# A change to a kernel

A Trainium2 kernel in raw Bass. Each change is traced through the code before it is run; then its result is given, and at the end why.

## The inputs

From the reference program:

~~~python
kernel_name = 'mk_flamingo_gated_d1_seqx_r8_2be15c'
~~~

The reference program's inputs, by name, type and shape:

~~~text
x: float32 [8, 128, 128]
ctx_1024: float32 [8, 128, 128]
g_xattn: float32 [1]
g_ffn: float32 [1]
L0_xattn_Wq: float32 [128, 128]
L0_xattn_bq: float32 [128]
L0_xattn_Wkv: float32 [128, 256]
L0_xattn_bkv: float32 [256]
L0_xattn_Wout: float32 [128, 128]
L0_xattn_bout: float32 [128]
L0_ffn_Wg: float32 [8, 128]
L0_ffn_W1: float32 [8, 512, 128]
L0_ffn_b1: float32 [8, 512]
L0_ffn_Wo: float32 [128, 256]
L0_ffn_bo: float32 [128]
~~~

## The kernel

This version passes the check below. Parts that the changes do not touch are left out, as marked.

~~~python
import concourse.bass as bass
from concourse import mybir
from contextlib import ExitStack
def flamingo_gated_block(nc, x, cT, pack1, wqkv, pack2, w1t, w1s, out):
    fp32, fp32r, u32 = mybir.dt.float32, mybir.dt.float32r, mybir.dt.uint32
    ALU, ACT, AX = mybir.AluOpType, mybir.ActivationFunctionType, mybir.AxisListType
    P, T, D = x.shape
    NH = 16
    HD = D // NH
    HG = 4
    GP = P // HG
    SCALE = float(HD) ** -0.5
    _, NE, H2 = w1t.shape
    HH = H2 // 2
    LN_EPS, TOP_EPS = 1e-5, 1e-9
    PAIRS = NE // 2
    VB = 265
    es = ExitStack()
    with es:
        def sb(name, shape, dt=fp32):
            return es.enter_context(nc.sbuf_tensor(name, shape, dt))
# ... lines 22 to 30 left out
        ident = pk1[:, 0:128]
        bqc, bkc, bvc = pk1[:, 129:130], pk1[:, 130:131], pk1[:, 131:132]
        gates = pk1[:, 132:134]
        wout = pk2[:, 0:128]
# ... lines 35 to 42 left out
        tanh_g = sb("tanh_g", [P, 2])
        wqs = sb("wqs", [D, D])
        bqs = sb("bqs", [D, 1])
        bvl = sb("bvl", [D, P])
        wout_t = sb("wout_t", [D, D])
        woT = sb("woT", [P, 2, D])
        wgc = sb("wgc", [D, NE])
        wg_hi = sb("wg_hi", [D, NE], fp32r)
        wg_lo = sb("wg_lo", [D, NE], fp32r)
# ... lines 52 to 63 left out
        q_stack = sb("q_stack", [P, HG, T, P], fp32r)
        k_stack = sb("k_stack", [P, HG, T, P], fp32r)
# ... lines 66 to 69 left out
        o_sb = sb("o_sb", [P, 2, 2 * P])
# ... lines 71 to 73 left out
        x1 = xs
        stats2 = sb("stats2", [P, T, 6])
        mv2 = sb("mv2", [P, T, 2])
        var2 = sb("var2", [P, T])
# ... lines 78 to 90 stand in the diff
        r2 = sb("r2", [P, RB])
        w2 = sb("w2", [P, RB, 2])
        eq8 = sb("eq8", [P, 2, RB, NE])
        comb = sb("comb", [P, T, NE])
        scomb = sb("scomb", [P, T])
        table = sb("table", [P, 1])
# ... lines 97 to 99 left out
        gl = sb("gl", [P, NE - 1, HH])
        gacc = sb("gacc", [P, 2, HH])
        gsum = sb("gsum", [P, 2, HH])
        gb = sb("gb", [P, HH])
        bo_share = sb("bo_share", [P, RB, D])
        gT = sb("gT", [P, 2, 2, P])
# ... lines 106 to 111 stand in the diff
        out_stored = [sem(f"out_stored{n}") for n in range(2)]
        row_loaded = [sem(f"row_loaded{n}") for n in range(2)]
# ... lines 114 to 116 left out
        pack2_loaded = sem("pack2_loaded")
# ... lines 118 to 130 left out
        pe_xn2_turned = sem("pe_xn2_turned")
        pe_logits = sem("pe_logits")
# ... lines 133 to 135 left out
        act_tanh = sem("act_tanh")
        act_k_ones = sem("act_k_ones")
        act_xT = sem("act_xT")
        act_q_high = sem("act_q_high")
        act_k_high = sem("act_k_high")
        act_v = sem("act_v")
        act_max_row = sem("act_max_row")
        act_probs = sem("act_probs")
        act_values = sem("act_values")
        act_attended = sem("act_attended")
        act_x_high = sem("act_x_high")
        act_logits = sem("act_logits")
        act_router_exp = sem("act_router_exp")
# ... lines 149 to 151 left out
        act_gated = sem("act_gated")
# ... lines 153 to 159 left out
        dve_k_low = sem("dve_k_low")
        dve_out_weights = sem("dve_out_weights")
# ... lines 162 to 164 left out
        dve_maxima = sem("dve_maxima")
# ... lines 166 to 173 left out
        dve_result = sem("dve_result")
        pool_constants = sem("pool_constants")
        pool_q_zeroed = sem("pool_q_zeroed")
        pool_v_zeroed = sem("pool_v_zeroed")
# ... lines 178 to 192 left out
        def on(t):
            return 0 <= t < T
# ... lines 195 to 198 left out
        def v_slot(t, half, k):
            cells = v_pad[:, :, :].rearrange("p b c -> p (b c)")
# ... lines 201 to 226 stand in the diff
            sp.dma_start(wproj[:, :], wqkv).then_inc(wqkv_loaded, 16)
            sp.dma_start(pk1[:, :], pack1).then_inc(pack1_loaded, 16)
            sp.dma_start(xs[:, 2:4], x[:, 2:4]).then_inc(x_loaded[1], 16)
            sp.dma_start(xs[:, 4:8], x[:, 4:8]).then_inc(x_loaded[2], 16)
            sp.dma_start(pk2[:, :], pack2).then_inc(pack2_loaded, 16)
# ... lines 232 to 253 left out
            def maxima_stacked(t):
                sp.wait_ge(act_max_row, t + 1)
                sp.dma_start(q_stack[3:128:32, :, t, :].bitcast(fp32),
                             max_row[:, t % 2, :].bitcast(fp32)).then_inc(row_loaded[t % 2], 16)
            w1_in(0)
            keys_stacked(0)
            queries_stacked(0)
            keys_stacked(1)
# ... lines 262 to 269 stand in the diff
                if t < 4:
                    w1_in(t)
            for t in range(T):
                sp.wait_ge(dve_result, t + 1)
# ... lines 274 to 277 left out
        def _(pool):
# ... lines 279 to 319 left out
            def second_norm(t):
                pool.wait_ge(dve_variance2, t + 1)
                nc.gpsimd.tensor_tensor(rstd2[:, t:t + 1], var2[:, t:t + 1], half_pow[:, 0:1],
                                        ALU.pow).then_inc(pool_rstd2, 1)
                pool.wait_ge(pool_rstd2, t + 1)
                if t == 0:
                    pool.wait_ge(pool_constants, 3)
                if t >= 2:
                    pool.wait_ge(pe_xn2_turned, t - 1)
                nc.gpsimd.tensor_scalar(xn2[:, t % 2, 0:D - 1], x1[:, t, 0:D - 1], mv2[:, t, 0:1], rstd2[:, t:t + 1],
                                        ALU.subtract, ALU.mult).then_inc(pool_xn2, 1)
            def expert_added(t, e):
                pool.wait_ge(dve_gated, NE * t + e + 1)
                if e > 1:
# ... lines 334 to 339 stand in the diff
                if b:
                    pool.wait_ge(pool_bias_residual, 2 * b)
                nc.gpsimd.tensor_tensor(bo_share[:, 0:t1 - t0, :], rep(bob_t[:, :], t1 - t0),
                                        bc(scomb[:, t0:t1], D), ALU.mult).then_inc(pool_bias_residual, 1)
# ... lines 344 to 350 stand in the diff
                                            ALU.add).then_inc(pool_residual, 1)
                if on(i - 2):
                    second_norm(i - 2)
                if 0 <= i < NE - 2:
                    w1_centred(i + 2)
# ... lines 356 to 375 stand in the diff
            act.dma_start(cts[:, 0:4], cT[:, 0:4]).then_inc(ctx_loaded[0], 16)
            act.dma_start(cts[:, 4:T], cT[:, 4:T]).then_inc(ctx_loaded[1], 16)
            def keys_high(n):
                t0, t1 = BATCH[n]
                act.wait_ge(pe_k_projected, n + 1)
                nc.scalar.activation(flat(k_hi[:, t0:t1, :]), ps[:, KB[n], 0:(t1 - t0) * P], ACT.Identity,
                                     bias=bkc).then_inc(act_k_high, 1)
            def inputs_turned(n):
                t0, t1 = BATCH[n]
                act.wait_ge(pe_xn_turned, n + 1)
                nc.scalar.copy(flat(xT[:, t0:t1, :]), ps[:, XB, 0:(t1 - t0) * P]).then_inc(act_xT, 1)
            def queries_high(n):
                t0, t1 = BATCH[n]
                act.wait_ge(pe_q_projected, n + 1)
                nc.scalar.activation(flat(q_hi[:, t0:t1, :]), ps[:, QB, 0:(t1 - t0) * P], ACT.Identity,
                                     bias=bqs[:, :]).then_inc(act_q_high, 1)
            def values_in(n):
                t0, t1 = BATCH[n]
                act.wait_ge(pe_v_projected, n + 1)
                nb = 2 * (t1 - t0)
                nc.scalar.copy(v_heads(2 * t0, nb)[:, :, :, 0:HD],
                               ps[:, VPB[n], 0:(t1 - t0) * P].rearrange("p (b k c) -> p b k c", b=nb,
                                                                       c=HD)).then_inc(act_v, 1)
            def exp(t, half):
                act.wait_ge(pe_scores, 2 * t + half + 1)
                if t >= 2:
                    act.wait_ge(pe_values, 2 * (t - 2) + half + 1)
                nc.scalar.activation(probs[:, t % 2, half, :, :], ps[:, SCB:SCB + 2, :], ACT.Exp).then_inc(act_probs, 1)
            def values_out(t):
# ... lines 405 to 417 stand in the diff
                    act.wait_ge(row_loaded[t % 2], 16 * (t // 2))
                nc.scalar.copy(max_row[:, t % 2, :], ps[0:NH, TMB, 0:P]).then_inc(act_max_row, 1)
            def attended_out(t):
                act.wait_ge(pe_attended_turned, t + 1)
                if t >= 2:
                    act.wait_ge(pe_attention_out, t - 1)
# ... lines 424 to 434 stand in the diff
            def sigmoid(n):
                if n >= 3:
                    act.wait_ge(dve_gated, 2 * (n - 2))
                b = pair_bank(n)
                if n < HALF_FORM:
                    act.wait_ge(pe_hidden, n + 1)
                    nc.scalar.activation(sig[:, n % 3, :, :], ps[:, b:b + 2, HH:H2], ACT.Tanh,
                                         scale=0.5).then_inc(act_half_sigmoids, 1)
                    act.wait_ge(act_half_sigmoids, n + 1)
                    nc.scalar.activation(sig[:, n % 3, :, :], sig[:, n % 3, :, :], ACT.Copy, bias=0.5,
                                         scale=0.5).then_inc(act_sigmoids, 1)
                    return
                for k, e in enumerate(((0, 2),) if n < LAST else ((0, 1), (1, 2))):
                    act.wait_ge(pe_hidden, n + 1 + k)
                    nc.scalar.activation(sig[:, n % 3, e[0]:e[1], :], ps[:, b + e[0]:b + e[1], HH:H2],
                                         ACT.Sigmoid).then_inc(act_sigmoids, 1)
            def hidden_out(t):
# ... lines 452 to 458 stand in the diff
                    last = nc.scalar.activation(flat(k_stack[:, g, t0:t1, :]), idle[:, 0:(t1 - t0) * P], ACT.Copy,
                                                bias=1.0)
                last.then_inc(act_k_ones, 1)
# ... lines 462 to 465 left out
            nc.scalar.activation(tanh_g[:, :], gates, ACT.Tanh).then_inc(act_tanh, 1)
# ... lines 467 to 469 left out
            queries_high(0)
            act.wait_ge(dve_v_zeroed, 1)
            keys_high(1)
            values_in(0)
            inputs_turned(1)
# ... lines 475 to 505 stand in the diff
                if on(i - 3):
# ... lines 507 to 522 stand in the diff
            chain = [0]
            def link(ins):
                chain[0] += 1
                ins.then_inc(dve_chain, 1)
                dve.wait_ge(dve_chain, chain[0])
            def statistics(n):
                tiles = range(*BATCH[n])
                dve.wait_ge(x_loaded[n], 16)
                for t in tiles:
                    last = nc.vector.bn_stats(stats[:, t, :], xs[:, t, :])
                link(last)
                for t in tiles:
                    last = nc.vector.bn_aggr(mv[:, t, :], stats[:, t, :])
# ... lines 536 to 541 left out
            def keys_low(n):
                t0, t1 = BATCH[n]
                dve.wait_ge(act_k_high, n + 1)
                nc.vector.scalar_tensor_tensor(flat(k_lo[:, t0:t1, :]), ps[:, KB[n], 0:(t1 - t0) * P], bkc,
                                               flat(k_hi[:, t0:t1, :]).bitcast(fp32), ALU.add,
                                               ALU.subtract).then_inc(dve_k_low, 1)
            def queries_low(n):
                t0, t1 = BATCH[n]
                dve.wait_ge(act_q_high, n + 1)
                nc.vector.scalar_tensor_tensor(flat(q_lo[:, t0:t1, :]), ps[:, QB, 0:(t1 - t0) * P], bqs[:, :],
                                               flat(q_hi[:, t0:t1, :]).bitcast(fp32), ALU.add,
# ... lines 553 to 564 stand in the diff
                o = ps[:, ATB, 0:2 * P].rearrange("p (k c) -> p k c", c=GP)[:, :, 0:2 * (HD + 1)].rearrange(
                    "p k (h c) -> p k h c", h=2)
# ... lines 567 to 569 left out
                link(nc.vector.reciprocal(rd, o[:, :, :, HD]))
                nc.vector.tensor_tensor(att[:, t % 2, :].rearrange("p (k h c) -> p k h c", h=2, c=HD),
                                        o[:, :, :, 0:HD], rd.unsqueeze(3).to_broadcast([P, NH // 2, 2, HD]),
                                        ALU.mult).then_inc(dve_attended, 1)
            def residual(t):
                dve.wait_ge(pe_attention_out, t + 1)
                if t == 0:
                    dve.wait_ge(pool_residual, 1)
                nc.vector.tensor_tensor(x1[:, t, :], ps[:, ATB, 0:D], x1[:, t, :], ALU.add).then_inc(dve_x1, 1)
                dve.wait_ge(dve_x1, t + 1)
                link(nc.vector.bn_stats(stats2[:, t, :], x1[:, t, :]))
                link(nc.vector.bn_aggr(mv2[:, t, :], stats2[:, t, :]))
                nc.vector.tensor_scalar(var2[:, t:t + 1], mv2[:, t, 1:2], LN_EPS, None,
# ... lines 583 to 589 stand in the diff
                n = t1 - t0
                for k in stages:
                    if k > 0:
                        dve.wait_ge(dve_routed, ROUTE_STAGES * b + k)
                    if k == 0:
                        dve.wait_ge(act_logits, t1)
                        for m in range(n):
                            last = nc.vector.max(top8[:, m, :], lg[:, t0 + m, :])
                    elif k == 1:
                        for m in range(n):
                            nc.vector.max_index(idx8[:, m, :], top8[:, m, :], lg[:, t0 + m, :])
                        last = nc.vector.tensor_tensor(dif8[:, 0:n, :], top8[:, 0:n, :], bc(top8[:, 0:n, 0], 8),
# ... lines 602 to 607 stand in the diff
                    elif k == 3:
                        for c in range(2):
                            nc.vector.tensor_tensor(eq8[:, c, 0:n, :], rep(iota8, n), bc(idxf[:, 0:n, c], NE),
                                                    ALU.is_equal)
                        last = nc.vector.scalar_tensor_tensor(den2[:, 0:n], sum8[:, 0:n], TOP_EPS, s2[:, 0:n],
                                                              ALU.mult, ALU.add)
                    elif k == 4:
                        last = nc.vector.reciprocal(r2[:, 0:n], den2[:, 0:n])
                    elif k == 5:
                        last = nc.vector.tensor_tensor(w2[:, 0:n, :], exp8[:, 0:n, 0:2], bc(r2[:, 0:n], 2), ALU.mult)
                    elif k == 6:
                        nc.vector.tensor_tensor(scomb[:, t0:t1], w2[:, 0:n, 0], w2[:, 0:n, 1], ALU.add)
                        for c in range(2):
                            last = nc.vector.tensor_tensor(eq8[:, c, 0:n, :], eq8[:, c, 0:n, :],
                                                           bc(w2[:, 0:n, c], NE), ALU.mult)
                    else:
                        last = nc.vector.tensor_tensor(comb[:, t0:t1, :], eq8[:, 0, 0:n, :], eq8[:, 1, 0:n, :],
# ... lines 625 to 655 left out
            def experts_sum(t):
                if t >= 2:
                    dve.wait_ge(pe_gated_turned, t - 1)
                if t < T - 1:
                    dve.wait_ge(dve_part_sums, t + 1)
                    dve.wait_ge(pool_experts_added, (NE - 3) * (t + 1))
                    nc.vector.tensor_tensor(gsum[:, t % 2, :], gb[:, :], gacc[:, t % 2, :],
                                            ALU.add).then_inc(dve_gated_sums, 1)
                else:
                    dve.wait_ge(dve_part_sums, T + 1)
                    link(nc.vector.tensor_tensor(gb[:, :], gb[:, :], gl[:, NE - 3, :], ALU.add))
                    dve.wait_ge(dve_gated, NE * T)
                    nc.vector.tensor_tensor(gsum[:, t % 2, :], gb[:, :], gl[:, NE - 2, :],
                                            ALU.add).then_inc(dve_gated_sums, 1)
            def result(t):
                dve.wait_ge(pool_bias_residual, 2 * (route_of(t) + 1))
# ... lines 672 to 678 stand in the diff
            dve.wait_ge(wqkv_loaded, 16)
            nc.vector.tensor_scalar(wqs[:, :], wproj[:, 0:D], SCALE, None, ALU.mult).then_inc(dve_wq_scaled, 1)
# ... lines 681 to 684 left out
            nc.vector.tensor_scalar(bqs[:, :], bqc, SCALE, None, ALU.mult).then_inc(dve_bq_scaled, 1)
            statistics(1)
            keys_low(0)
            dve.wait_ge(dve_bq_scaled, 1)
            queries_low(0)
# ... lines 690 to 715 stand in the diff
                                                   ALU.add).then_inc(dve_bout_scaled, 1)
                if i == 1:
                    nc.vector.tensor_scalar(woT[:, :, :].rearrange("p k d -> p (k d)"), wo_in, tanh_g[:, 1:2], None,
                                            ALU.mult).then_inc(dve_ffn_weights, 1)
                    nc.vector.tensor_scalar(bob_t[:, :], bob, tanh_g[:, 1:2], None,
                                            ALU.mult).then_inc(dve_ffn_weights, 1)
# ... lines 722 to 725 left out
                if i > FIRST_PAIR_SLOT:
                    if pairs_of(i)[0] % PAIRS == 0:
                        experts_sum(pairs_of(i)[0] // PAIRS - 1)
                    gated(pairs_of(i)[0])
                if on(i - 1):
                    attended(i - 1)
# ... lines 732 to 755 stand in the diff
        @block.tensor
        def _(pe):
            mm = nc.tensor.matmul
            def keys(n):
                t0, t1 = BATCH[n]
                if n == 0:
                    pe.wait_ge(wqkv_loaded, 16)
                    pe.wait_ge(ctx_loaded[0], 16)
                if n == 2:
                    pe.wait_ge(ctx_loaded[1], 16)
                    pe.wait_ge(dve_k_low, 1)
                mm(ps[:, KB[n], 0:(t1 - t0) * P], wproj[:, D:2 * D], flat(cts[:, t0:t1, :]), start=True,
                   stop=True).then_inc(pe_k_projected, 1)
# ... lines 769 to 775 stand in the diff
                last.then_inc(pe_v_projected, 1)
            def inputs_turned(n):
                t0, t1 = BATCH[n]
                if n == 0:
                    pe.wait_ge(pack1_loaded, 16)
                    pe.wait_ge(dve_xn, 2)
                else:
                    pe.wait_ge(pool_xn, t1 - 2)
                    pe.wait_ge(act_xT, n)
                for t in range(t0, t1):
                    last = nc.tensor.transpose(ps[:, XB, (t - t0) * P:(t - t0 + 1) * P], xn[:, t, :], ident)
                last.then_inc(pe_xn_turned, 1)
            def queries(n):
                t0, t1 = BATCH[n]
                pe.wait_ge(act_xT, n + 1)
                if n == 0:
                    pe.wait_ge(dve_wq_scaled, 1)
                else:
                    pe.wait_ge(dve_q_low, n)
                mm(ps[:, QB, 0:(t1 - t0) * P], wqs[:, :], flat(xT[:, t0:t1, :]), start=True,
                   stop=True).then_inc(pe_q_projected, 1)
            def max_scores(t, half):
                n = 2 * t + half
                if half == 0:
                    for b in range(3):
# ... lines 801 to 812 stand in the diff
                pe.wait_ge(dve_maxima, 2 * (t + 1))
                if t == 0:
                    pe.wait_ge(dve_k_low, 2)
                else:
                    pe.wait_ge(act_max_row, t)
                nc.tensor.transpose(ps[:, TMB, 0:P], neg_max[:, t % 2, :], ident).then_inc(pe_maxima_turned, 1)
            def scores(t, half):
                n = 2 * t + half
# ... lines 821 to 827 stand in the diff
                    for b in range(2):
                        r = slice(GP * (2 * half + b), GP * (2 * half + b + 1))
                        last = mm(ps[:, SCB + b, P * g:P * (g + 1)], k_stack[r, g, t, :], q_stack[r, g, t, :],
                                  start=True, stop=True)
                last.then_inc(pe_scores, 1)
            def weighted(t, half):
                pe.wait_ge(act_probs, 2 * t + half + 1)
# ... lines 835 to 842 left out
                for gp in range(2):
                    for r in range(HG):
                        last = mm(ps[GP * r:GP * (r + 1), PVB, P * gp:P * (gp + 1)], v_slot(t, half, HG * gp + r),
# ... lines 846 to 848 left out
            def values_turned(t):
                pe.wait_ge(act_values, t + 1)
                if t == 0:
                    pe.wait_ge(dve_bout_scaled, 1)
                else:
                    pe.wait_ge(dve_x1, t)
                for k in range(2):
                    last = nc.tensor.transpose(ps[:, ATB, P * k:P * (k + 1)], o_sb[:, t % 2, P * k:P * (k + 1)], ident)
                last.then_inc(pe_values_turned, 1)
            def attended_turned(t):
                pe.wait_ge(dve_attended, t + 1)
                nc.tensor.transpose(ps[:, ATB, 0:P], att[:, t % 2, :], ident).then_inc(pe_attended_turned, 1)
            def attention_out(t):
                pe.wait_ge(act_attended, t + 1)
                mm(ps[:, ATB, 0:D], attT[:, t % 2, :], wout_t[:, :], start=True,
                   stop=True).then_inc(pe_attention_out, 1)
            def second_norm_turned(t):
# ... lines 866 to 880 stand in the diff
                    pe.wait_ge(dve_x_low, t + 1)
                if n == 0:
                    pe.wait_ge(dve_maxima, 2 * T)
# ... lines 884 to 890 stand in the diff
                if t == 0:
                    pe.wait_ge(pool_w1_low, 2 * j + 2)
                for e in (2 * j, 2 * j + 1):
                    o = ps[:, pair_bank(n) + e % 2, :]
                    mm(o, x_hi[:, t, :], w_hi[:, e, :], start=True, stop=False)
                    mm(o, x_hi[:, t, :], w_lo[:, e, :], start=False, stop=False)
                    last = mm(o, x_lo[:, t, :], w_hi[:, e, :], start=False, stop=True)
                    if n == LAST and e % 2 == 0:
                        last.then_inc(pe_hidden, 1)
                last.then_inc(pe_hidden, 1)
            def down(t):
                pe.wait_ge(act_gated, t + 1)
                if t >= 1:
                    pe.wait_ge(dve_result, t)
# ... lines 905 to 935 stand in the diff
            queries(0)
            keys(1)
# ... lines 938 to 949 stand in the diff
                    weighted(i - 1, 0)
# ... lines 951 to 970 stand in the diff
                    second_norm_turned(i - 3)
                if on(i + 2):
# ... lines 973 to 995 stand in the diff
    import numpy as np
# ... lines 997 to 1000 left out
    T, P, D = x.shape
    Wkv, bkv = f["L0_xattn_Wkv"], f["L0_xattn_bkv"]
    W1, b1, Wo, Wg = f["L0_ffn_W1"], f["L0_ffn_b1"], f["L0_ffn_Wo"], f["L0_ffn_Wg"]
    NE, H2, _ = W1.shape
# ... lines 1005 to 1045 left out
~~~

## The check

Each version is built for the chip and then run in the instruction-level simulator with its race detector on. The run must end, and the outputs must be finite and agree with the reference within bounds. A version can fail by a data race, a semaphore race, a deadlock, NaN or inf, wrong values, a read of memory that it has not written, or a refusal by the build. The simulator fills memory that was never written with NaN and refuses most reads of bytes that still belong to an earlier tile.

## Change 1, to the kernel above

~~~diff
--- before.py
+++ after.py
@@ -78,13 +78,14 @@
         rstd2 = sb("rstd2", [P, T])
         xn2 = sb("xn2", [P, 2, D])
         x_hi, x_lo = q_hi, q_lo
-        RB = 3
+        RB = 4
         lg = sb("lg", [P, T, NE])
         top8 = sb("top8", [P, RB, 8])
         idx8 = sb("idx8", [P, RB, 8], u32)
         idxf = sb("idxf", [P, RB, 2])
         dif8 = sb("dif8", [P, RB, 8])
         exp8 = sb("exp8", [P, RB, 8])
+        neg8 = sb("neg8", [P, RB, 8])
         sum8 = sb("sum8", [P, RB])
         s2 = sb("s2", [P, RB])
         den2 = sb("den2", [P, RB])
@@ -106,6 +107,8 @@
         y = sb("y", [P, 2, D])
         ps = es.enter_context(nc.psum_tensor("ps", [P, 8, 512], fp32))
         MXB, SCB, PVB, ATB, TMB = 0, 2, 4, 5, 6
+        values_at, norm_at, logits_at = ps[:, PVB, 0:2 * P], ps[:, PVB, 0:P], ps[:, PVB, 0:NE]
+        turned_at, down_at = ps[:, PVB, 0:2 * P], ps[:, ATB, 0:D]
         x_loaded = [sem(f"x_loaded{n}") for n in range(3)]
         ctx_loaded = [sem(f"ctx_loaded{n}") for n in range(2)]
         w1_loaded = [sem(f"w1_loaded{n}") for n in range(4)]
@@ -201,26 +204,29 @@
             at = t * 2 * VB + 256 * half + GP * k
             return cells[:, at:at + GP]
         BATCH = ((0, 2), (2, 4), (4, 8))
-        KB, VPB, QB, XB = (7, 6, 7), (2, 3, 2), 4, 5
-        FILL = (16, (3, 2), (2, 3), (1, 2))
+        KB, VPB, QB, XB = (7, 6, 7), (2, 3, 5), 4, 5
+        FILL = {"start": 16, "front": 2, "lead": 4, 0: (3, 4), 1: (2, 2), 2: (2, 2), 3: (2, 2), 4: (2, 2)}
         LAST = T * PAIRS - 1
         LAST_ADDED = 3
         FIRST_PAIR_SLOT = 5
-        EARLY = 12
-        HALF_FORM = 14
-        steps = range(-2, T + 3)
-        ROUTED = ((0, 2), (2, 5), (5, 8))
+        LATE = 2 * (T - FIRST_PAIR_SLOT)
+        HALF_FORM = LATE
+        TURN = {LATE + 4: 0, LATE + 7: 1, **{PAIRS * (t + 1) + 2: t for t in range(2, T - 1)}}
+        DOWN = {LATE + 5: 0, LATE + 8: 1, **{PAIRS * (t + 1) + 3: t for t in range(2, T - 1)}}
+        ROUTED = ((0, 2), (2, 4), (4, 8))
         ROUTE_STAGES = 8
-        ROUTE_LAST = {EARLY: range(0, 2), EARLY + 1: (2, 3), EARLY + 2: (4, 5), EARLY + 3: (6, 7)}
+        ROUTE_LAST = {LATE + 7: (0, 1), LATE + 8: (2, 3), LATE + 9: (4, 5, 6, 7)}
         def route_of(t):
             return [b for b, (t0, t1) in enumerate(ROUTED) if t0 <= t < t1][0]
         def pairs_of(i):
             first = 2 * (i - FIRST_PAIR_SLOT)
-            return (first, first + 1) if i >= FIRST_PAIR_SLOT else ()
+            return (first, first + 1) if FIRST_PAIR_SLOT <= i < T else ()
         def pair_bank(n):
-            return (0, 6)[n % 2] if n < 6 else (2, 0, 6)[(n - 6) % 3]
+            return (0, 6)[n % 2] if n < LATE else (2, 0, 6)[(n - LATE) % 3]
         def pair_before(n):
-            return n - 2 if n < 6 else {6: -1, 7: 4, 8: 5}.get(n, n - 3)
+            return n - 2 if n < LATE else {LATE: -1, LATE + 1: LATE - 2, LATE + 2: LATE - 1}.get(n, n - 3)
+        def max_bank(t, half):
+            return SCB if t < 2 and half == 1 else MXB
         @block.sync
         def _(sp):
             sp.dma_start(xs[:, 0:2], x[:, 0:2]).then_inc(x_loaded[0], 16)
@@ -262,8 +268,8 @@
             queries_stacked(1)
             w1_in(1)
             maxima_stacked(0)
+            maxima_stacked(1)
             keys_stacked(2)
-            maxima_stacked(1)
             queries_stacked(2)
             for t in range(2, T):
                 maxima_stacked(t)
@@ -334,6 +340,11 @@
                     pool.wait_ge(pool_experts_added, (NE - 3) * t + e - 1)
                 nc.gpsimd.tensor_tensor(gacc[:, t % 2, :], gacc[:, t % 2, :], gl[:, e - 1, :],
                                         ALU.add).then_inc(pool_experts_added, 1)
+            def pair_added(n):
+                t, j = n // PAIRS, n % PAIRS
+                for e in (2 * j, 2 * j + 1):
+                    if 1 <= e < (NE - 2 if t < T - 1 else LAST_ADDED + 1):
+                        expert_added(t, e)
             def bias_residual(b):
                 t0, t1 = ROUTED[b]
                 pool.wait_ge(dve_routed, ROUTE_STAGES * (b + 1))
@@ -344,7 +355,7 @@
                 pool.wait_ge(pool_bias_residual, 2 * b + 1)
                 nc.gpsimd.tensor_tensor(x1[:, t0:t1, :], x1[:, t0:t1, :], bo_share[:, 0:t1 - t0, :],
                                         ALU.add).then_inc(pool_bias_residual, 1)
-            for i in steps:
+            for i in range(T + 1):
                 if i == 1:
                     pool.wait_ge(dve_bout_scaled, 1)
                     nc.gpsimd.tensor_tensor(x1[:, :, :], xs[:, :, :], rep(bout_t[:, :], T),
@@ -356,20 +367,16 @@
                 for e in {0: (0,), 1: (1,), 2: (2,), 3: (3, 4), 4: (5,), 5: (6,), 6: (7,)}.get(i, ()):
                     w1_low(e)
                 for n in pairs_of(i):
-                    t, j = n // PAIRS, n % PAIRS
-                    for e in (2 * j, 2 * j + 1):
-                        if 1 <= e < NE - 2:
-                            expert_added(t, e)
-                if i == T + 1:
+                    pair_added(n)
+                if i == T - 1:
                     bias_residual(0)
-                if i == T + 2:
+            for n in range(LATE, T * PAIRS):
+                pair_added(n)
+                if n == LATE + 2:
                     bias_residual(1)
-            for n in range(EARLY, T * PAIRS):
-                t, j = n // PAIRS, n % PAIRS
-                for e in (2 * j, 2 * j + 1):
-                    if 1 <= e < (NE - 2 if t < T - 1 else LAST_ADDED + 1):
-                        expert_added(t, e)
-                if n == EARLY + 4:
+                if n == LATE + 3:
+                    second_norm(T - 1)
+                if n == LATE + 11:
                     bias_residual(2)
         @block.scalar
         def _(act):
@@ -405,13 +412,13 @@
                 act.wait_ge(pe_values, 2 * (t + 1))
                 if t >= 2:
                     act.wait_ge(pe_values_turned, t - 1)
-                nc.scalar.copy(o_sb[:, t % 2, :], ps[:, PVB, 0:2 * P]).then_inc(act_values, 1)
+                nc.scalar.copy(o_sb[:, t % 2, :], values_at).then_inc(act_values, 1)
             def x_high(t):
                 if t == 0:
                     for n in range(3):
                         act.wait_ge(q_stacked[n], 48)
                 act.wait_ge(pe_xn2_turned, t + 1)
-                nc.scalar.copy(x_hi[:, t, :], ps[:, PVB, 0:P]).then_inc(act_x_high, 1)
+                nc.scalar.copy(x_hi[:, t, :], norm_at).then_inc(act_x_high, 1)
             def maxima_row(t):
                 act.wait_ge(pe_maxima_turned, t + 1)
                 if t >= 2:
@@ -424,11 +431,16 @@
                 nc.scalar.copy(attT[:, t % 2, :], ps[:, ATB, 0:P]).then_inc(act_attended, 1)
             def logits_out(t):
                 act.wait_ge(pe_logits, t + 1)
-                nc.scalar.copy(lg[:, t, :], ps[:, PVB, 0:NE]).then_inc(act_logits, 1)
+                nc.scalar.copy(lg[:, t, :], logits_at).then_inc(act_logits, 1)
             def router_exp(b):
                 act.wait_ge(dve_routed, ROUTE_STAGES * b + 2)
                 n = ROUTED[b][1] - ROUTED[b][0]
-                nc.scalar.activation(exp8[:, 0:n, :], dif8[:, 0:n, :], ACT.Exp).then_inc(act_router_exp, 1)
+                if b < 2:
+                    nc.scalar.activation(exp8[:, 0:n, :], dif8[:, 0:n, :], ACT.Exp).then_inc(act_router_exp, 1)
+                else:
+                    nc.scalar.activation(exp8[:, 0:n, :], dif8[:, 0:n, :], ACT.Sigmoid)
+                    nc.scalar.activation(neg8[:, 0:n, :], dif8[:, 0:n, :], ACT.Sigmoid,
+                                         scale=-1.0).then_inc(act_router_exp, 1)
             def w1_high(e):
                 act.wait_ge(pool_w1_centred, e + 1)
                 nc.scalar.copy(w_hi[:, e, :], w1[:, e, :]).then_inc(act_w1_high, 1)
@@ -452,7 +464,7 @@
                 act.wait_ge(pe_gated_turned, t + 1)
                 if t >= 2:
                     act.wait_ge(pe_ffn_out, t - 1)
-                nc.scalar.copy(gT[:, t % 2, :, :], ps[:, 4, 0:2 * P]).then_inc(act_gated, 1)
+                nc.scalar.copy(gT[:, t % 2, :, :], turned_at).then_inc(act_gated, 1)
             def keys_ones(n):
                 t0, t1 = BATCH[n]
                 for g in range(HG):
@@ -475,31 +487,29 @@
             queries_high(1)
             values_in(1)
             keys_ones(2)
-            for i in steps:
-                if i == -2:
-                    keys_high(2)
-                    inputs_turned(2)
-                if i == -1:
-                    queries_high(2)
-                    act.wait_ge(pool_v_zeroed, 1)
-                    values_in(2)
-                if on(i):
-                    exp(i, 0)
+            keys_high(2)
+            maxima_row(0)
+            inputs_turned(2)
+            queries_high(2)
+            maxima_row(1)
+            act.wait_ge(pool_v_zeroed, 1)
+            values_in(2)
+            for i in range(T):
+                exp(i, 0)
                 if on(i - 1):
                     values_out(i - 1)
                 if i == FIRST_PAIR_SLOT:
                     router_exp(0)
-                if i == T:
+                if i == T - 1:
                     router_exp(1)
-                if i >= FIRST_PAIR_SLOT:
+                if pairs_of(i):
                     sigmoid(pairs_of(i)[0])
-                if on(i):
-                    exp(i, 1)
+                exp(i, 1)
                 if on(i - 3):
                     x_high(i - 3)
                 if on(i + 2):
                     maxima_row(i + 2)
-                if i >= FIRST_PAIR_SLOT:
+                if pairs_of(i):
                     sigmoid(pairs_of(i)[1])
                 if on(i - 1):
                     attended_out(i - 1)
@@ -507,16 +517,27 @@
                     logits_out(i - 3)
                 for e in {0: (0, 1), 1: (2, 3), 2: (4,), 3: (5,), 4: (6,), 5: (7,)}.get(i, ()):
                     w1_high(e)
-            for n in range(EARLY, T * PAIRS):
+            nc.scalar.activation(table[:, :], tanh_g[:, 0:1], ACT.Sigmoid)
+            values_out(T - 1)
+            for n in range(LATE, T * PAIRS):
                 sigmoid(n)
-                if n == EARLY:
+                if n == LATE:
+                    x_high(T - 3)
+                if n == LATE + 1:
+                    attended_out(T - 1)
+                    logits_out(T - 3)
+                if n == LATE + 2:
+                    x_high(T - 2)
+                if n == LATE + 3:
+                    logits_out(T - 2)
+                if n == LATE + 5:
+                    x_high(T - 1)
+                if n == LATE + 6:
+                    logits_out(T - 1)
+                if n == LATE + 7:
                     router_exp(2)
-                if n == HALF_FORM - 1:
-                    nc.scalar.activation(table[:, :], tanh_g[:, 0:1], ACT.Sigmoid)
-                if n in (EARLY, EARLY + 1):
-                    hidden_out(n - EARLY)
-                elif n > EARLY + 1 and n % PAIRS == 2:
-                    hidden_out(n // PAIRS - 1)
+                if n in TURN:
+                    hidden_out(TURN[n])
             hidden_out(T - 1)
         @block.vector
         def _(dve):
@@ -553,12 +574,13 @@
                                                ALU.subtract).then_inc(dve_q_low, 1)
             def maxima(t, half):
                 dve.wait_ge(pe_max_scores, 2 * t + half + 1)
+                b = max_bank(t, half)
                 if half == 0 and t >= 2:
                     dve.wait_ge(pe_maxima_turned, t - 1)
                 if half == 0 and t == 0:
                     dve.wait_ge(pool_constants, 3)
                 nc.vector.tensor_reduce(neg_max[:, t % 2, 8 * half:8 * half + 8].rearrange("p (b g) -> p b g", b=2),
-                                        ps[:, MXB:MXB + 2, :].rearrange("p b (g j) -> p b g j", g=HG),
+                                        ps[:, b:b + 2, :].rearrange("p b (g j) -> p b g j", g=HG),
                                         AX.X, ALU.max, negate=True).then_inc(dve_maxima, 1)
             def attended(t):
                 dve.wait_ge(pe_values_turned, t + 1)
@@ -583,7 +605,7 @@
                                         ALU.add).then_inc(dve_variance2, 1)
             def x_low(t):
                 dve.wait_ge(act_x_high, t + 1)
-                nc.vector.tensor_tensor(x_lo[:, t, :], ps[:, PVB, 0:P], x_hi[:, t, :].bitcast(fp32),
+                nc.vector.tensor_tensor(x_lo[:, t, :], norm_at, x_hi[:, t, :].bitcast(fp32),
                                         ALU.subtract).then_inc(dve_x_low, 1)
             def route(b, stages):
                 t0, t1 = ROUTED[b]
@@ -602,6 +624,9 @@
                                                        ALU.subtract)
                     elif k == 2:
                         dve.wait_ge(act_router_exp, b + 1)
+                        if b == 2:
+                            link(nc.vector.reciprocal(neg8[:, 0:n, :], neg8[:, 0:n, :]))
+                            link(nc.vector.tensor_tensor(exp8[:, 0:n, :], exp8[:, 0:n, :], neg8[:, 0:n, :], ALU.mult))
                         nc.vector.tensor_reduce(sum8[:, 0:n], exp8[:, 0:n, :], AX.X, ALU.add)
                         nc.vector.tensor_copy(idxf[:, 0:n, :], idx8[:, 0:n, 0:2])
                         last = nc.vector.tensor_tensor(s2[:, 0:n], exp8[:, 0:n, 0], exp8[:, 0:n, 1], ALU.add)
@@ -672,7 +697,7 @@
                 dve.wait_ge(pe_ffn_out, t + 1)
                 if t >= 2:
                     dve.wait_ge(out_stored[t % 2], 16 * (t // 2))
-                nc.vector.tensor_tensor(y[:, t % 2, :], ps[:, 5, 0:D], x1[:, t, :], ALU.add).then_inc(dve_result, 1)
+                nc.vector.tensor_tensor(y[:, t % 2, :], down_at, x1[:, t, :], ALU.add).then_inc(dve_result, 1)
             nc.vector.memset(idle[:, :], 0.0).then_inc(dve_idle_zeroed, 1)
             nc.vector.memset(v_pad[:, 0:T, :], 0.0).then_inc(dve_v_zeroed, 1)
             statistics(0)
@@ -690,26 +715,25 @@
             statistics(2)
             keys_low(1)
             queries_low(1)
-            for i in steps:
-                if i == -2:
-                    maxima(0, 0)
+            for t in range(2):
+                maxima(t, 0)
+                maxima(t, 1)
+            keys_low(2)
+            maxima(2, 0)
+            queries_low(2)
+            dve.wait_ge(pack2_loaded, 16)
+            dve.wait_ge(act_tanh, 1)
+            nc.vector.tensor_scalar(wout_t[:, :], wout, tanh_g[:, 0:1], None, ALU.mult).then_inc(dve_out_weights, 1)
+            nc.vector.tensor_scalar(bvl[:, :], ident, 0.0, bvc, ALU.mult, ALU.add).then_inc(dve_out_weights, 1)
+            for i in range(T):
                 if on(i - 2):
                     residual(i - 2)
-                if i == -1:
-                    keys_low(2)
                 if i == FIRST_PAIR_SLOT:
                     route(0, range(0, 2))
-                if i == T:
+                if i == T - 1:
                     route(1, range(0, 2))
                 if on(i + 2):
                     maxima(i + 2, 1)
-                if i == -1:
-                    queries_low(2)
-                    dve.wait_ge(pack2_loaded, 16)
-                    dve.wait_ge(act_tanh, 1)
-                    nc.vector.tensor_scalar(wout_t[:, :], wout, tanh_g[:, 0:1], None,
-                                            ALU.mult).then_inc(dve_out_weights, 1)
-                    nc.vector.tensor_scalar(bvl[:, :], ident, 0.0, bvc, ALU.mult, ALU.add).then_inc(dve_out_weights, 1)
                 if i == 0:
                     dve.wait_ge(pe_value_bias, 1)
                     nc.vector.scalar_tensor_tensor(bout_t[:, :], boutb, tanh_g[:, 0:1], ps[:, ATB, 0:D], ALU.mult,
@@ -732,24 +756,33 @@
                 if i == FIRST_PAIR_SLOT:
                     route(0, range(2, ROUTE_STAGES))
                     gated(pairs_of(i)[0])
-                if i == T:
+                if i == T - 1:
                     route(1, range(2, ROUTE_STAGES))
                 if on(i + 3):
                     maxima(i + 3, 0)
                 if on(i - 3):
                     x_low(i - 3)
-                if i >= FIRST_PAIR_SLOT:
+                if pairs_of(i):
                     gated(pairs_of(i)[1])
-            for n in range(EARLY, T * PAIRS):
+            residual(T - 2)
+            for n in range(LATE, T * PAIRS):
                 gated(n)
+                if n % PAIRS == 0:
+                    experts_sum(n // PAIRS - 1)
+                if n == LATE:
+                    attended(T - 1)
+                    x_low(T - 3)
+                if n == LATE + 2:
+                    residual(T - 1)
+                    x_low(T - 2)
+                if n == LATE + 5:
+                    x_low(T - 1)
                 if n in ROUTE_LAST:
                     route(2, ROUTE_LAST[n])
-                if n % PAIRS == 0:
-                    experts_sum(n // PAIRS - 1)
-                if n in (EARLY + 1, EARLY + 2):
-                    result(n - EARLY - 1)
-                elif n % PAIRS == PAIRS - 1 and EARLY + 2 < n < LAST:
-                    result(n // PAIRS - 1)
+                if n - 1 in DOWN and DOWN[n - 1] < 2:
+                    result(DOWN[n - 1])
+                elif n in DOWN and 2 <= DOWN[n] < T - 2:
+                    result(DOWN[n])
             experts_sum(T - 1)
             result(T - 2)
             result(T - 1)
@@ -769,7 +802,7 @@
             def values(n):
                 t0, t1 = BATCH[n]
                 if n == 2:
-                    pe.wait_ge(act_v, 1)
+                    pe.wait_ge(act_xT, 3)
                 for t in range(t0, t1):
                     last = mm(ps[:, VPB[n], (t - t0) * P:(t - t0 + 1) * P], cts[:, t, :], wproj[:, 2 * D:3 * D],
                               start=True, stop=True)
@@ -801,12 +834,15 @@
                         if t == BATCH[b][0]:
                             pe.wait_ge(k_stacked[b], 48)
                             pe.wait_ge(q_stacked[b], 48)
-                if n >= 1:
-                    pe.wait_ge(dve_maxima, n)
+                if n == 1:
+                    pe.wait_ge(act_v, 2)
+                elif n >= 2:
+                    pe.wait_ge(dve_maxima, n - 1 if n < 5 else n)
+                o = max_bank(t, half)
                 for g in range(HG):
                     for b in range(2):
                         r = slice(GP * (2 * half + b), GP * (2 * half + b + 1))
-                        last = mm(ps[:, MXB + b, P * g:P * (g + 1)], q_stack[r, g, t, :], k_stack[r, g, t, :],
+                        last = mm(ps[:, o + b, P * g:P * (g + 1)], q_stack[r, g, t, :], k_stack[r, g, t, :],
                                   start=True, stop=True)
                 last.then_inc(pe_max_scores, 1)
             def maxima_turned(t):
@@ -821,7 +857,7 @@
                 if n >= 1:
                     pe.wait_ge(act_probs, n)
                 else:
-                    pe.wait_ge(act_v, 3)
+                    pe.wait_ge(dve_maxima, 4)
                 if half == 0:
                     pe.wait_ge(row_loaded[t % 2], 16 * (t // 2 + 1))
                 for g in range(HG):
@@ -866,15 +902,17 @@
                 pe.wait_ge(act_values, min(t + 3, T))
                 if t >= 1:
                     pe.wait_ge(act_logits, t)
+                if t == T - 1:
+                    pe.wait_ge(act_gated, 1)
                 pe.wait_ge(pool_xn2, t + 1)
-                nc.tensor.transpose(ps[:, PVB, 0:P], xn2[:, t % 2, :], ident).then_inc(pe_xn2_turned, 1)
+                nc.tensor.transpose(norm_at, xn2[:, t % 2, :], ident).then_inc(pe_xn2_turned, 1)
             def logits(t):
                 pe.wait_ge(dve_x_low, t + 1)
                 if t == 0:
                     pe.wait_ge(dve_ffn_weights, 3)
-                mm(ps[:, PVB, 0:NE], x_hi[:, t, :], wg_hi[:, :], start=True, stop=False)
-                mm(ps[:, PVB, 0:NE], x_hi[:, t, :], wg_lo[:, :], start=False, stop=False)
-                mm(ps[:, PVB, 0:NE], x_lo[:, t, :], wg_hi[:, :], start=False, stop=True).then_inc(pe_logits, 1)
+                mm(logits_at, x_hi[:, t, :], wg_hi[:, :], start=True, stop=False)
+                mm(logits_at, x_hi[:, t, :], wg_lo[:, :], start=False, stop=False)
+                mm(logits_at, x_lo[:, t, :], wg_hi[:, :], start=False, stop=True).then_inc(pe_logits, 1)
             def experts(n):
                 t, j = n // PAIRS, n % PAIRS
                 if j == 0:
@@ -884,7 +922,7 @@
                 if n == 1:
                     pe.wait_ge(act_max_row, T)
                     pe.wait_ge(dve_k_low, 3)
-                if n == 6:
+                if n == LATE:
                     pe.wait_ge(act_probs, 2 * T)
                 if pair_before(n) >= 0:
                     pe.wait_ge(dve_gated, 2 * (pair_before(n) + 1))
@@ -905,31 +943,22 @@
                 else:
                     pe.wait_ge(dve_x1, T)
                 for k in range(2):
-                    last = mm(ps[:, 5, 0:D], gT[:, t % 2, k, :], woT[:, k, :], start=(k == 0), stop=(k == 1))
+                    last = mm(down_at, gT[:, t % 2, k, :], woT[:, k, :], start=(k == 0), stop=(k == 1))
                 last.then_inc(pe_ffn_out, 1)
             def turn(t):
                 pe.wait_ge(dve_gated_sums, t + 1)
-                if t == 0:
-                    pe.wait_ge(act_logits, T)
+                if t < 2:
+                    pe.wait_ge(act_logits, T - 1 + t)
                 else:
                     pe.wait_ge(act_gated, t)
                 for k in range(2):
-                    last = nc.tensor.transpose(ps[:, 4, P * k:P * (k + 1)], gsum[:, t % 2, P * k:P * (k + 1)], ident)
+                    last = nc.tensor.transpose(turned_at[:, P * k:P * (k + 1)], gsum[:, t % 2, P * k:P * (k + 1)], ident)
                 last.then_inc(pe_gated_turned, 1)
             def keep_busy(n, bank):
                 for _ in range(n):
                     mm(ps[:, bank, :], idle[:, 0:P], idle[:, :], start=True, stop=True)
-            def keep_busy_in_slot(i, place):
-                if i < 0:
-                    if i == -2 and place == 0:
-                        pe.wait_ge(act_v, 2)
-                    keep_busy(FILL[1][place], 3)
-                elif i < FIRST_PAIR_SLOT:
-                    if i == 0 and place == 0:
-                        pe.wait_ge(dve_k_low, 3)
-                    keep_busy(FILL[2 if i < 2 else 3][place], 7)
             pe.wait_ge(dve_idle_zeroed, 1)
-            keep_busy(FILL[0], XB)
+            keep_busy(FILL["start"], XB)
             keys(0)
             inputs_turned(0)
             values(0)
@@ -938,12 +967,22 @@
             values(1)
             inputs_turned(1)
             queries(1)
-            for i in steps:
-                if i == -2:
-                    keys(2)
-                    max_scores(0, 0)
-                if on(i):
-                    scores(i, 0)
+            max_scores(0, 0)
+            max_scores(0, 1)
+            keys(2)
+            pe.wait_ge(act_xT, 2)
+            keep_busy(FILL["front"], XB)
+            max_scores(1, 0)
+            inputs_turned(2)
+            max_scores(1, 1)
+            maxima_turned(0)
+            queries(2)
+            max_scores(2, 0)
+            values(2)
+            maxima_turned(1)
+            keep_busy(FILL["lead"], SCB)
+            for i in range(T):
+                scores(i, 0)
                 if on(i - 2):
                     attention_out(i - 2)
                 if on(i - 1):
@@ -951,20 +990,17 @@
                     weighted(i - 1, 1)
                 if i == 0:
                     pe.wait_ge(dve_out_weights, 2)
-                    pe.wait_ge(act_xT, 3)
+                    pe.wait_ge(act_v, 3)
                     mm(ps[:, ATB, 0:D], bvl[:, :], wout_t[:, :], start=True, stop=True).then_inc(pe_value_bias, 1)
                 if on(i + 2):
                     max_scores(i + 2, 1)
-                if i >= FIRST_PAIR_SLOT:
+                if pairs_of(i):
                     experts(pairs_of(i)[0])
-                if i == -2:
-                    inputs_turned(2)
-                if i == -1:
-                    queries(2)
-                    values(2)
-                keep_busy_in_slot(i, 0)
-                if on(i):
-                    scores(i, 1)
+                else:
+                    if i == 0:
+                        pe.wait_ge(dve_k_low, 3)
+                    keep_busy(FILL[i][0], KB[2])
+                scores(i, 1)
                 if on(i - 1):
                     values_turned(i - 1)
                 if on(i - 3):
@@ -973,23 +1009,38 @@
                     maxima_turned(i + 2)
                 if on(i + 3):
                     max_scores(i + 3, 0)
-                if i >= FIRST_PAIR_SLOT:
+                if pairs_of(i):
                     experts(pairs_of(i)[1])
-                keep_busy_in_slot(i, 1)
+                else:
+                    keep_busy(FILL[i][1], KB[2])
                 if on(i - 1):
                     attended_turned(i - 1)
                 if on(i - 3):
                     logits(i - 3)
-            for n in range(EARLY, T * PAIRS):
+            attention_out(T - 2)
+            weighted(T - 1, 0)
+            weighted(T - 1, 1)
+            for n in range(LATE, T * PAIRS):
                 experts(n)
-                if n in (EARLY, EARLY + 1):
-                    turn(n - EARLY)
-                elif n > EARLY + 1 and n % PAIRS == 2:
-                    turn(n // PAIRS - 1)
-                if n in (EARLY + 1, EARLY + 2):
-                    down(n - EARLY - 1)
-                elif n > EARLY + 2 and n % PAIRS == 3:
-                    down(n // PAIRS - 1)
+                if n == LATE:
+                    values_turned(T - 1)
+                    second_norm_turned(T - 3)
+                if n == LATE + 1:
+                    attended_turned(T - 1)
+                    logits(T - 3)
+                if n == LATE + 2:
+                    attention_out(T - 1)
+                    second_norm_turned(T - 2)
+                if n == LATE + 3:
+                    logits(T - 2)
+                if n == LATE + 5:
+                    second_norm_turned(T - 1)
+                if n == LATE + 6:
+                    logits(T - 1)
+                if n in TURN:
+                    turn(TURN[n])
+                if n in DOWN:
+                    down(DOWN[n])
             turn(T - 1)
             down(T - 1)
 def kernel(**inputs):
~~~

### Trace

1. The diff by hunk.
- Buffers: `RB` 3 to 4; new SBUF tile `neg8`; names `values_at`, `norm_at`, `logits_at`, `turned_at` (bank 4) and `down_at` (bank 5).
- Constants: `VPB[2]` is bank 5; `LATE`, `TURN`, `DOWN`, `ROUTED`, `ROUTE_LAST`, `pair_bank`, `pair_before` and `max_bank` are new or changed.
- SP: `maxima_stacked(1)` moves before `keys_stacked(2)`.
- Pool: loop over `range(T + 1)`, then a tail from `LATE`.
- ACT: `router_exp(2)` becomes two Sigmoids; `keys_high(2)`, `maxima_row(0)` and others are hoisted; tail from `LATE`.
- DVE: maxima of tiles 0 and 1 hoisted and bank-switched; reciprocal and multiply for b == 2; tail reordered, with `result` chosen through `DOWN`.
- PE: new waits in `values`, `max_scores`, `scores`, `second_norm_turned`, `turn`; new lead-in and tail.

2. Constants. `BATCH` ends at 8 and `x[:, 4:8]` is the last load, so T = 8. `w1_low` runs over e = 0..7, so NE = 8 and PAIRS = 4. The old loop to slot 10 gave 12 pairs from slot 5, which matches `EARLY = 12`. Hence LATE = 2*(8-5) = 6 and LAST = 31. TURN = {10:0, 13:1, 14:2, 18:3, 22:4, 26:5, 30:6}. DOWN = {11:0, 14:1, 15:2, 19:3, 23:4, 27:5, 31:6}. No keys collide.

3. Lead-in banks. Does `max_scores(0, 1)` in banks 2 and 3 overwrite projected values? Values 0 and 1 lie in banks 2 and 3, and n == 1 has `pe.wait_ge(act_v, 2)`. For n = 2, 3, 4 the wait is `dve_maxima` 1, 2, 3: n = 2 reuses bank 0 after maxima 0, n = 3 reuses bank 2 after maxima 1, and n = 4 reuses bank 0 after the third. For n = 5 the wait is 5, which covers maxima(2, 0). The distances match the banks.

4. Does `keep_busy(FILL["lead"], SCB)` hit bank 2 while DVE reads it? `maxima_turned(1)` before it on PE waits `dve_maxima` 4, and `scores(0, 0)` waits 4 too. The "front" filler in bank 5 follows `pe.wait_ge(act_xT, 2)`. `values(2)` in bank 5 waits `act_xT` 3, so ACT has read the transposes. The bias matmul in bank 5 waits `act_v` 3. Slot fillers in bank 7 follow `dve_k_low` 3. No overlap remains here.

5. Lead-in cycles. PE issues `keys(2)`, `inputs_turned(2)`, `maxima_turned(0)`, `queries(2)`, `values(2)`, `maxima_turned(1)`. ACT takes `keys_high(2)`, `maxima_row(0)`, `inputs_turned(2)`, `queries_high(2)`, `maxima_row(1)`, `values_in(2)`. The cross order of `maxima_row(0)` and `inputs_turned(2)` needs `maxima_turned(0)` on PE, whose inputs are maxima 1 and 2; `max_scores(1, 1)` before it needs only maxima 2. DVE produces four maxima first. All can proceed.

6. Tail banks. `experts(6)` uses bank 2 after `act_probs` 16. `experts(7)` uses bank 0, previous user pair 4; `experts(8)` bank 6, previous pair 5; `experts(9)` bank 2, previous pair 6. The `pair_before` values 4, 5, 6 match.

7. Bank 4 in the tail: `turn(0)` at n = 10 waits `act_logits` 7; `second_norm_turned(7)` at n = 11 waits `act_gated` 1; `turn(1)` at n = 13 waits `act_logits` 8; `turn(2)` at n = 14 waits `act_gated` 2. Each writer follows the last reader. The body of `weighted` is partly left out, but its place after `logits(4)` is the same as in the old slot 8.

8. Routing. Is `neg8` written before it is read? `router_exp(2)` writes it and increments `act_router_exp` to 3; DVE stage 2 waits 3. Sigmoid(d)/Sigmoid(-d) is exp(d), and Sigmoid(-d) is at least 0.5 because d is at most 0. The two in-place operations are each linked. DVE stage 1 at n = 13 gives `dve_routed` 18, which `router_exp(2)` at n = 13 awaits after `sigmoid(13)`; no cycle.

9. Pool tail. `second_norm(7)` at n = 9 waits `dve_variance2` 8, from `residual(7)` at DVE n = 8, and `pe_xn2_turned` 6, from PE n = 6. PE uses its result at n = 11. `bias_residual(2)` at n = 17 follows stage 7 at n = 15. These progress.

10. The `result` calls. The lines are `if n - 1 in DOWN and DOWN[n - 1] < 2: result(DOWN[n - 1])` and `elif n in DOWN and 2 <= DOWN[n] < T - 2: result(DOWN[n])`. Trips:
- n = 12: DOWN[11] = 0, so result(0), `dve_result` 1.
- n = 15: DOWN[14] = 1 is below 2, so result(1), `dve_result` 2. The `elif` is not reached, though DOWN[15] = 2.
- n = 16: DOWN[15] = 2 fails the first test, and 16 is not a key.
- n = 19: result(3); then 23: result(4), 27: result(5), followed by result(6) and result(7).

Is result(2) issued elsewhere? After the loop come only `result(T - 2)` and `result(T - 1)`, tiles 6 and 7. Tile 2 has no call.

11. Consequence. PE reaches `down(2)` at n = 15 with `dve_result` 2, which passes and gives `pe_ffn_out` 3. At n = 19 `down(3)` has `pe.wait_ge(dve_result, t)`, that is 3. The third increment can only come from result(3), which has `dve.wait_ge(pe_ffn_out, t + 1)`, that is 4. `pe_ffn_out` 4 is the increment of `down(3)`. PE and DVE wait on each other. SP also stops at `dve_result` 3.

12. Can something release it? The only printed increment of `dve_result` is in `result`, and of `pe_ffn_out` in `down`. Neither is called out of this order, so the cycle holds on every schedule.

13. Weighing. The bank and semaphore checks before n = 19 close on printed waits, so no earlier race is found. The skipped tile 2 is certain and would also have left its output unstored, but the stall is met first. Forecast: the run stops with PE in `down(3)` and DVE in `result(3)`, a deadlock.

Verdict before the run: it deadlocks (chance of passing: 2 in 100).

### Result

The version deadlocked.

~~~text
DeadlockException: Deadlock detected!
simulate(): machine quiescent with 15 timeline(s) still parked — deadlock:
  Core 0: DVE waits for PE, PE waits for DVE.
  Core 0: DVE is stuck at I-1149 (EventSemaphore, just before kernel.py:700): pe_ffn_out (Sem138) is 3 and must be >= 4. PE I-2148 (Matmult, kernel.py:946) would add 1, but comes 1 instruction after I-2147, where PE is stuck; 4 more instructions would add to it.
  Core 0: PE is stuck at I-2147 (Matmult, kernel.py:946): dve_result (Sem177) is 2 and must be >= 3. DVE I-1150 (TensorTensor, kernel.py:700) would add 1, but comes 1 instruction after I-1149, where DVE is stuck; 4 more instructions would add to it.
  Core 0: SP is stuck at I-123 (DMACopy, kernel.py:280): dve_result (Sem177) is 2 and must be >= 3. DVE I-1150 (TensorTensor, kernel.py:700) would add 1, but comes 1 instruction after I-1149, where DVE is stuck; 4 more instructions would add to it.
  Core 0: PL is stuck at I-321 (TensorTensor, kernel.py:341): dve_gated (Sem174) is 40 and must be >= 42. DVE I-1154 (TensorScalarPtr, kernel.py:669) would add 1, but comes 3 instructions after I-1149, where DVE is stuck; 23 more instructions would add to it.
  Core 0: ACT is stuc
~~~

## Trying a fix

Steps 10 and 11 found this fault: the `elif` drops `result(2)` at n = 15, leaving `dve_result` at 2 where PE needs 3, and `pe_ffn_out` at 3 where DVE needs 4. A repair must issue `result(2)` directly after `result(1)`; an independent `if` does that.

~~~diff
--- before.py
+++ after.py
@@ -782,5 +782,5 @@
                 if n - 1 in DOWN and DOWN[n - 1] < 2:
                     result(DOWN[n - 1])
-                elif n in DOWN and 2 <= DOWN[n] < T - 2:
+                if n in DOWN and 2 <= DOWN[n] < T - 2:
                     result(DOWN[n])
             experts_sum(T - 1)
~~~

At n = 15 DVE now issues `result(1)`, which raises `dve_result` to 2 and frees `down(2)`, then `result(2)`, which raises it to 3 and frees `down(3)`. No other trip meets both conditions, so tiles 0 to 7 each get one call, in order. The remaining risk is a fault in the part after n = 19 that the stall hid, or wrong values from the router's Sigmoid ratio; printed waits there close, so a pass is likely. Chance of passing: 88 in 100.

The patched version passed the check.

The run confirms that the patch cures the fault: the cycle is gone and the rest of the tail ends with agreeing values; the patched version was not run on a chip. It gives up no part of the change and adds no order beyond the `DOWN` table. The cause's "must issue `result(2)` directly after `result(1)`" is too strong: the call has to come after `result(1)` and before `result(3)`, so n = 16 would also serve.

## Why change 1 failed

The deciding rule is in the code: `down(t)` waits for `dve_result` t, and `result(t)` waits for `pe_ffn_out` t + 1, so the two must alternate tile by tile with none skipped.

The kernel before the change issued `result(1)` at `EARLY + 2` = 14 and `result(2)` at 15, so no trip owed two calls. The waits are real and cannot be satisfied; the Trainium skill's page "Debugging Trainium Hangs" lists unsatisfiable semaphore waits as a cause of hangs.

The trace in hindsight. Step 10 decided it, by running the trips at n = 15 and 16 and finding no call for tile 2. Steps 11 and 12 turned that into the stall that the message shows. The "left its output unstored" of step 13 is loose: SP waits by count with `sp.wait_ge(dve_result, t + 1)`, so without the stall `result(3)` would have released the wait for tile 2, and the wait for tile 7 would have been left one short.

Step 7 leaned on the partly omitted body of `weighted`. The first run already shows that the lead-in order of step 5 progresses. The bank ordering of steps 3, 4, 6 and 7 is supported by the patched version's pass in the simulator, which settles nothing about a chip.

To carry over. When a schedule picks its calls through `if`/`elif`, list every trip and count the calls per tile: where both conditions hold in one trip, as they do here for the adjacent keys 14 and 15 of `DOWN`, that trip owes two calls and loses one. Then follow the missing increment to its waiters.
